# Audio front end, two attention layers and two mixture-of-experts layers

A Trainium2 kernel in raw Bass, and a series of changes to it. Each change is traced through the code, then its result is given.

The kernel takes 16 examples through an audio front end, a top-k attention layer, a mixture-of-experts layer, a feature-map attention layer and a second mixture-of-experts layer. Each engine has its own program. After the front end the tensor and vector engines walk the same sequence from `slots()`, twelve slots per batch, so that stages of different batches overlap in the eight PSUM banks. The last layer, `moe`, runs batch by batch: matrix products from `m1_up`, a Gelu on the scalar engine, a weighting in `m1_hidden` and products from `m1_down`. Named semaphores that count batches or steps order the engines, and many SBUF buffers are doubled by batch or step parity.

## The inputs

The reference program's inputs, by name, type and shape:

~~~text
x: float32 [16, 40000]
L0_tok_mel_filters: float32 [40, 51]
L0_tok_dct: float32 [13, 40]
L0_tok_w_proj: float32 [13, 192]
L0_tok_b_proj: float32 [192]
L0_attn_w_qkv: float32 [192, 576]
L0_attn_w_proj: float32 [192, 192]
L0_attn_b_proj: float32 [192]
L0_ffn_Wr: float32 [192, 8]
L0_ffn_br: float32 [8]
L0_ffn_Wgu: float32 [8, 192, 384]
L0_ffn_bgu: float32 [8, 384]
L0_ffn_Wd: float32 [8, 192, 192]
L0_ffn_bd: float32 [8, 192]
L1_attn_w_qkv: float32 [576, 192]
L1_attn_b_qkv: float32 [576]
L1_attn_w_proj: float32 [192, 192]
L1_attn_b_proj: float32 [192]
L1_attn_projection: float32 [64, 16]
L1_ffn_router_w: float32 [16, 192]
L1_ffn_w1: float32 [192, 3072]
L1_ffn_w2: float32 [3072, 192]
~~~

## The kernel

This version passes the check below. Parts that the changes do not touch are left out, as marked.

~~~python
from contextlib import ExitStack
import numpy as np
import concourse.bass as bass
from concourse import mybir
F32 = mybir.dt.float32
ALU = mybir.AluOpType
ACT = mybir.ActivationFunctionType
AX = mybir.AxisListType
B = 16
P = 125
N = 2 * P
G = 2 * B
C = 192
HEADS = 12
DH = C // HEADS
VW = DH + 1
FRAME = 100
BINS = FRAME // 2 + 1
MELS = 40
MFCC = 13
TOPK = 100
E0 = 8
# ... lines 23 to 25 left out
M = 64
EPS_LN = 1e-5
EPS_LOG = 1e-6
EPS_RELU = 1e-3
ALPHA = 1.702
LIMIT = 7.0
BIG = 3.0e38
CH = 2 * N
NCH = B * N // CH
ROUNDS = (TOPK + 7) // 8
WINDOW = 16
AIM = TOPK - WINDOW // 2 - 0.5
GUESS = 0.2833 / 2.7
FULL = 1024.0
SHIFT = (WINDOW - 0.5) / 2
EDGE = (WINDOW / 2) ** 2 - ((WINDOW - 1) / 2) ** 2
SLOPE = 1.0 / (2.7 * 193.2)
FAR = 4096.0
UH = 4
UT = 2 * UH
UNITS = 3 * B
UB = 6
class Chain:
    def __init__(self, eng, sem):
        self.eng, self.sem, self.k = eng, sem, 0
    def start(self):
        self.eng.sem_clear(self.sem)
        self.k = 0
    def mark(self, ins):
        self.k += 1
        ins.then_inc(self.sem, 1)
    def settle(self):
        if self.k:
            self.wait()
    def wait(self, but=0):
        self.eng.wait_ge(self.sem, self.k - but)
    def link(self, ins):
        self.mark(ins)
        self.wait()
def ge(eng, sem, value):
    if isinstance(value, int) and value <= 0:
        return
    eng.wait_ge(sem, value)
def batches(eng, body):
    body(0, 0, True, False)
    body(1, 1, False, False)
    with eng.Fori(2, B - 2, 2) as i:
        body(i, 0, False, False)
        body(i + 1, 1, False, False)
    body(B - 2, 0, False, False)
    body(B - 1, 1, False, True)
def unit(b, g, p, k):
    n = g - k
    bb, gg, pp = b + n // 3, n % 3, (p + n // 3) % 2
    if isinstance(bb, int) and not 0 <= bb < B:
        return None
    return bb, gg, pp, 3 * bb + gg, 3 * pp + gg
def qk_slot(u):
    return u[4] % 2
n_par = qk_slot
X_AT = 40
LG_AT = 41
COMB_AT = 46
UP_AT = 47
DOWN_AT = UP_AT + 3
END_AT = UP_AT + 15
CN_AT = END_AT + 3
CX_AT = CN_AT + 1
CQ_AT = CX_AT + 1
CF_AT = CQ_AT + 2
CC_AT = CF_AT + 6
CO_AT = CC_AT + 1
CT_AT = CO_AT + 1
CP_AT = CT_AT + 1
CEND_AT = CP_AT + 1
SLOTS = 12 * (B - 1) + CEND_AT + 1
GUS, DNS = 3, 4
RING = 4
def slots():
    for T in range(SLOTS):
        yield T, T // 12, T // 4 % 3, T % 4, T // 12 % 2
def at_slot(T, offset):
    b, rest = divmod(T - offset, 12)
    return b if rest == 0 and 0 <= b < B else None
def m0_at(T, offset):
    b, t = divmod(T - offset, 12)
    return (b, t) if 0 <= b < B else None
def has(b):
    return not isinstance(b, int) or 0 <= b < B
def build(nc, d, out):
    with ExitStack() as ctx:
        def sb(name, shape):
            return ctx.enter_context(nc.sbuf_tensor(name, shape, F32))
        def sem(name):
            return ctx.enter_context(nc.semaphore(name))
        bank = [ctx.enter_context(nc.psum_tensor(f"bank{i}", [128, 512], F32)) for i in range(8)]
# ... lines 122 to 129 left out
        def phase():
            at[0] = 0
# ... lines 132 to 174 left out
        T_LO, Y_LO, T_HI, Y_HI = range(4)
# ... lines 176 to 194 left out
        side = ctx.enter_context(nc.sbuf_tensor("side", [P, 2, 3 * UT], mybir.dt.int32))
        lost = ctx.enter_context(nc.sbuf_tensor("lost", [1, 1], mybir.dt.int32))
        badi = ctx.enter_context(nc.sbuf_tensor("badi", [1, 1], mybir.dt.int32))
# ... lines 198 to 219 left out
        rows = nc.dram_tensor("comb_rows", [2, E0, N], F32, kind="Internal").ap()
# ... lines 221 to 261 left out
        pt_ps, pt_set, pv_ps = sem("pt_ps"), sem("pt_set"), sem("pv_ps")
        rsum_set = [sem("rsum_setA"), sem("rsum_setC")]
        o_set = [sem("o_setA"), sem("o_setC")]
        ot_ps = [sem("ot_psA"), sem("ot_psC")]
        ot_set = [sem("ot_setA"), sem("ot_setC")]
        proj_ps = [sem("proj_psA"), sem("proj_psC")]
        h_set = {k: sem("h_set_" + k) for k in "ABCD"}
        lg_ps = [sem("lg_ps0"), sem("lg_ps1")]
        rt_step = sem("rt_step")
        dl_set = [sem("dl_set0"), sem("dl_set1")]
        el_set = [sem("el_set0"), sem("el_set1")]
        comb_set = [sem("comb_set0"), sem("comb_set1")]
        ct_ps = [sem("ct_ps0"), sem("ct_ps1")]
        ct_set = [sem("ct_set0"), sem("ct_set1")]
        row_set = [sem("row_set0"), sem("row_set1")]
        bc_set = sem("bc_set")
        wgu_set = [sem(f"wgu_set{i}") for i in range(GUS)]
        wdn_set = [sem(f"wdn_set{i}") for i in range(DNS)]
        ring_set = [sem(f"ring_set{i}") for i in range(RING)]
# ... lines 281 to 293 left out
        LOADS = {
            "tok": ["dct", "wtok", "dft", "mel2"],
            "a": ["iota", "ident", "a_qk", "a_v", "a_p"],
            "b": ["b_r", "b_bg", "b_bu", "b_bd"],
            "c": ["c_qk", "c_v", "c_bd", "c_p"],
            "d": ["d_r", "d_1", "d_2"],
        }
        n_loads = {k: 16 * len(v) for k, v in LOADS.items()}
        n_loads["tok"] += 32
        n_loads["c"] += 48
        MO = {0: dict(ph=1, E=E0, load="b"), 1: dict(ph=3, E=E1, load="d")}
        def ring_value(b, s):
            return 64 * b + (16, 32, 64)[s // RING]
        @block.sync
        def _(sp):
            def load_up(n):
                ge(sp, up_ps[0], n + 1 - GUS)
                s = n % 12
                for i, name in enumerate(("b_g", "b_u")):
                    sp.dma_start(wgu[:, n % GUS, i, :, :],
                                 d[name][:, :, 128 * s:128 * s + 128]).then_inc(wgu_set[n % GUS], 16)
            def load_down(n):
                ge(sp, down_ps[0], n + 1 - DNS)
                sp.dma_start(wdn[:, n % DNS, :], d["b_d"][:, n % 12, :]).then_inc(wdn_set[n % DNS], 16)
            def spread_rows(b):
                dr = rows[b % 2]
                sp.wait_ge(ct_set[0], b + 1)
                ge(sp, gc_set, 12 * (b - 1))
                sp.dma_start(dr, combT[0:E0, b % 2, :]).then_inc(row_set[0], 16)
                sp.wait_ge(row_set[0], 16 * (b + 1))
                for s in range(T0):
                    n = 12 * b + s
                    ge(sp, gc_set, n + 1 - RING)
                    dst = ring[:, s % RING, :]
                    if s < E0:
                        sp.dma_start(dst, dr[s:s + 1, :].to_broadcast([128, N])).then_inc(ring_set[s % RING], 16)
                    else:
                        for lo in (0, 1):
# ... lines 332 to 336 left out
                    if n + 1 < 12 * B:
                        load_down(n + 1)
            sp.dma_start(frames, d["frames"]).then_inc(loaded["tok"], 16)
            for k in ("tok", "a", "b", "c", "d"):
                if k == "d":
                    load_up(0)
                    load_up(1)
                    load_down(0)
                    for b in range(B):
                        spread_rows(b)
                    sp.wait_ge(h_set["B"], B)
                if k == "tok":
                    sp.dma_start(mel_tok[MELS:MELS + 1, :], d["btok"]).then_inc(loaded["tok"], 16)
                for name in LOADS[k]:
                    sp.dma_start(w[name][:], d[name]).then_inc(loaded[k], 16)
                if k == "c":
                    bias, of = w["c_bqk"], d["c_bqk"]
                    sp.dma_start(bias[:, 0:4], of).then_inc(loaded[k], 16)
                    sp.dma_start(bias[64:128, 4:8], of[0:64, :]).then_inc(loaded[k], 16)
                    sp.dma_start(bias[0:64, 4:8], of[64:128, :]).then_inc(loaded[k], 16)
        @block.gpsimd
        def _(pool):
            pool.memset(lge, 1.0)
            pool.memset(ones_col[:], 1.0)
# ... lines 361 to 368 left out
            def spread(b, p):
                pool.wait_ge(row_set[1], (b + 1) * 16)
                ge(pool, hid_set[1], (b - 1) * 12)
                pool.tensor_tensor(carrier[0:1, 1:2], carrier[0:1, 2:3], carrier[0:1, 2:3], ALU.add)
                ins = pool.partition_broadcast(cbcs[:, p, :, :].rearrange("q e n -> q (e n)"), crows)
                ins.then_inc(bc_set, 1)
            def body(b, p, first, last):
                if first:
                    spread(0, 0)
                if not last:
                    spread(b + 1, 1 - p)
            batches(pool, body)
        @block.tensor
        def _(pe):
            ident = w["ident"]
            def two_k(dst, lhs, rhs):
                for t in (0, 1):
                    ins = pe.matmul(dst, lhs(t), rhs(t), start=t == 0, stop=t == 1)
                return ins
            def transposes(src, dst):
                for t in (0, 1):
                    for half in (0, 1):
                        ins = pe.transpose(dst[:, t * N + half * P:t * N + half * P + P],
                                           src[:, half, 128 * t:128 * t + 128], ident[0:P, 0:P])
                return ins
            def x_transpose(ph, b, p, src=None):
                pe.wait_ge(xn_set[ph], b + 1)
                transposes(xn[:, p, :, :] if src is None else src, bank[0]).then_inc(xt_ps[ph], 1)
            def token_major(dst, b, p, wt, n, src=xT):
                for half in (0, 1):
                    ins = two_k(dst[0:P, half * n:half * n + n],
                                lambda t: src[:, p, t, half * P:half * P + P],
                                lambda t: wt[:, t, :])
                return ins
            pe.wait_ge(loaded["tok"], n_loads["tok"])
            pe.wait_ge(consts_set, 1)
            pe.matmul(bank[5][0:MELS, 0:C], w["dct"][:], w["wtok"][:],
                      start=True, stop=True).then_inc(w_tok_ps, 1)
            for c in range(NCH + 2):
                if c < NCH:
                    ge(pe, sq_set, c - 1)
                    pe.matmul(bank[c % 2][0:2 * BINS, 0:CH], w["dft"][:],
                              frames[:, c * CH:(c + 1) * CH], start=True, stop=True).then_inc(dft_ps, 1)
                if 1 <= c <= NCH:
                    k = c - 1
                    pe.wait_ge(sq_set, k + 1)
                    ge(pe, log_set, k)
                    pe.matmul(bank[4][0:MELS, 0:CH], w["mel2"][:], sq[:, k % 2, :],
                              start=True, stop=True).then_inc(mel_ps, 1)
                if c >= 2:
                    k = c - 2
# ... lines 420 to 427 left out
                    ins.then_inc(tok_ps, 1)
            pe.wait_ge(loaded["a"], n_loads["a"])
            pe.wait_ge(under_set, 1)
            def a_qk(u):
# ... lines 432 to 440 left out
            def a_v(b, p):
                pe.wait_ge(xt_set[0], min(b + 2, B))
                token_major(bank[0], b, p, w["a_v"], C).then_inc(v_ps, 1)
            def a_scores(u, s):
# ... lines 445 to 454 left out
            def a_flag(n):
                pe.wait_ge(bad_set, n + 1)
                ge(pe, bad_read, n)
                pe.wait_ge(qk_set, min(n + 6, UNITS))
                pe.matmul(bank[1][0:1, 2 * N:2 * N + 1], bad[:], ones_col[0:P, :],
                          start=True, stop=True).then_inc(bad_ps, 1)
# ... lines 461 to 483 left out
            def o_transpose(k, b, dst):
                pe.wait_ge(o_set[k], b + 1)
                transposes(o_sb[:], dst).then_inc(ot_ps[k], 1)
# ... lines 487 to 493 left out
            def a_proj(b):
                project(0, b, bank[0], w["a_p"])
            def route(m, b, p):
                E = MO[m]["E"]
                pe.wait_ge(xt_set[MO[m]["ph"]], b + 1)
                if m == 0:
                    token_major(bank[0], b, p, w["b_r"], E, xTb).then_inc(lg_ps[0], 1)
                else:
                    ge(pe, ct_set[1], b)
                    token_major(bank[4], b, p, w["d_r"], E).then_inc(lg_ps[1], 1)
            def comb_transpose(m, b, p):
                pe.wait_ge(comb_set[m], b + 1)
                E = MO[m]["E"]
                for half in (0, 1):
                    ins = pe.transpose(bank[4 * m][0:E, 64 + half * P:64 + half * P + P],
                                       comb[:, half, 0:E], ident[0:P, 0:P])
                ins.then_inc(ct_ps[m], 1)
            def m0_up(b, s):
                n = 12 * b + s
                pe.wait_ge(wgu_set[n % GUS], 32 * (n // GUS + 1))
                ge(pe, u_set, n)
                for i in (0, 1):
                    ins = two_k(bank[5][:, i * N:(i + 1) * N],
                                lambda t: wgu[:, n % GUS, i, t, :], lambda t: xTb[:, b % 2, t, :])
                ins.then_inc(up_ps[0], 1)
            def m0_down(b, s):
                D = bank[6]
# ... lines 521 to 547 left out
            def c_v(b):
                pe.wait_ge(xt_set[2], b + 1)
                pe.wait_ge(bad_read, min(3 * b + 13, UNITS))
                for half in (0, 1):
                    ins = two_k(bank[1][0:P, half * C:half * C + C],
                                lambda t: xTc[:, t, half * P:half * P + P], lambda t: w["c_v"][:, t, :])
                ins.then_inc(cv_ps, 1)
            def c_feature(b, u):
# ... lines 556 to 559 left out
                F = bank[7]
# ... lines 561 to 595 left out
            a_qk(unit(0, 0, 0, 0))
            pe.wait_ge(loaded["b"], n_loads["b"])
            pe.wait_ge(loaded["c"], n_loads["c"])
            pe.wait_ge(bd2_set, 1)
            for T, i, g, s, p in slots():
# ... lines 601 to 618 left out
                if b is not None:
                    pe.wait_ge(h_set["A"], b + 1)
                    x_transpose(1, b, b % 2, xnb)
                b = at_slot(T, COMB_AT)
# ... lines 623 to 641 left out
                    else:
                        project(1, b, bank[7], w["c_p"])
                if was[0]:
                    a_pv(*was)
                b = at_slot(T, LG_AT)
                if b is not None:
                    route(0, b, b % 2)
                b = at_slot(T, CX_AT)
                if b is not None:
                    pe.wait_ge(dl_set[0], min(b + 3, B))
                    x_transpose(2, b, b % 2, xnb)
                if g == 1 and s == 3 and has(i + 1):
                    ge(pe, v_set, i)
                    ge(pe, dl_set[0], i - 2)
                    ge(pe, xt_set[2], i - 4)
                    x_transpose(0, i + 1, 1 - p)
                if g == 2 and s == 0 and has(i):
                    ge(pe, dl_set[0], i - 2)
                    a_v(i, p)
                if g == 2 and s == 3 and has(i - 2):
                    ge(pe, ct_set[0], i - 2)
                    pe.wait_ge(v_set, min(i + 1, B))
                    o_transpose(0, i - 2, bank[0])
                step = m0_at(T, UP_AT)
                if step:
                    m0_up(*step)
            def m1_up(b, p, s):
                ge(pe, gelu_set, 12 * b + s - 2)
                for i in (0, 1):
                    at = 128 * (2 * s + i)
                    ins = two_k(bank[1 + s % 3][:, i * N:(i + 1) * N],
                                lambda t: w["d_1"][:, t, at:at + 128], lambda t: xT[:, p, t, :])
                ins.then_inc(up_ps[1], 1)
            def m1_down(b, p, s):
                D = bank[5 + p]
                if s == 0:
                    ge(pe, h_set["D"], b - 1)
                pe.wait_ge(hid_set[1], 12 * b + s + 1)
                for i in (0, 1):
                    for half in (0, 1):
                        ins = pe.matmul(D[0:P, half * C:(half + 1) * C],
                                        hid[:, s % 2, i, half * P:half * P + P], w["d_2"][:, 2 * s + i, :],
                                        start=(s == 0 and i == 0 and half == 0),
                                        stop=(s == 11 and i == 1), skip_group_check=True)
                ins.then_inc(down_ps[1], 1)
            def moe():
                pe.wait_ge(loaded["d"], n_loads["d"])
                def body(b, p, first, last):
                    if first:
                        x_transpose(3, 0, 0)
                        route(1, 0, 0)
                        comb_transpose(1, 0, 0)
                    for s in range(12):
                        m1_up(b, p, s)
                        if s >= 2:
                            m1_down(b, p, s - 2)
                        elif not first:
                            m1_down(b - 1, 1 - p, 10 + s)
                        if not last:
                            if s == 1:
                                x_transpose(3, b + 1, 1 - p)
                            if s == 2:
                                route(1, b + 1, 1 - p)
                            if s == 6:
                                comb_transpose(1, b + 1, 1 - p)
                batches(pe, body)
                m1_down(B - 1, 1, 10)
                m1_down(B - 1, 1, 11)
            moe()
        @block.scalar
        def _(sc):
            sc.wait_ge(consts_set, 1)
            for c in range(NCH + 1):
# ... lines 715 to 719 left out
                if c >= 1:
# ... lines 721 to 723 left out
                    sc.activation(lge[0:MELS, k % 2, :], bank[4][0:MELS, 0:CH], ACT.Ln,
                                  bias=c_log[0:MELS, :]).then_inc(log_set, 1)
            def norm_std(ph):
                sc.wait_ge(stat_set[ph], B)
                sc.activation(std[:], mv[ph][:, :, 1:2], ACT.Sqrt, bias=c_ln[0:P, :]).then_inc(std_set[ph], 1)
            def x_copy(ph, b, p, users, dst=xT):
                sc.wait_ge(xt_ps[ph], b + 1)
                for s, v in users:
                    ge(sc, s, v)
                sc.copy(dst[:, p, 0, :], bank[0][:, 0:N])
                sc.copy(dst[:, p, 1, :], bank[0][:, N:2 * N]).then_inc(xt_set[ph], 1)
            def o_copy(k, b, src):
                sc.wait_ge(ot_ps[k], b + 1)
                if k == 0:
                    ge(sc, proj_ps[1], b - 3)
                else:
                    sc.wait_ge(proj_ps[0], min(b + 4, B))
                sc.copy(oT[:, 0, :], src[:, 0:N])
                sc.copy(oT[:, 1, :], src[:, N:2 * N]).then_inc(ot_set[k], 1)
# ... lines 743 to 750 left out
            def a_v(b, p):
                sc.wait_ge(v_ps, b + 1)
                ge(sc, pv_ps, 12 * (b - 1))
                for half in (0, 1):
                    ins = sc.copy(vaug[:, p, half, :, 0:DH],
                                  bank[0][0:P, half * C:(half + 1) * C].rearrange("p (a d) -> p a d", a=HEADS))
                ins.then_inc(v_set, 1)
# ... lines 758 to 785 left out
            def a_pt(u, s):
                n = u[3]
                sc.wait_ge(pt_ps, UH * n + s + 1)
                ge(sc, pv_ps, UH * n + s - 1)
                sc.copy(pT[:, s % 2, :, :].rearrange("p g n -> p (g n)"),
                        bank[3][0:P, 0:2 * N]).then_inc(pt_set, 1)
# ... lines 792 to 801 left out
            def ct_copy(m, b, p):
                E = MO[m]["E"]
# ... lines 804 to 808 left out
            def send_row(b, p):
                sc.wait_ge(ct_set[1], b + 1)
                ge(sc, bc_set, b)
                sc.dma_start(crows, combT[0:E1, p, :]).then_inc(row_set[1], 16)
            def store(b, p):
                sc.wait_ge(h_set["D"], b + 1)
                sc.dma_start(out[b], osb[:, p, :, :]).then_inc(stored[p], 16)
            def r_exp(m, b):
                E = MO[m]["E"]
                sc.wait_ge(dl_set[m], b + 1)
                sc.activation(el[:, :, 0:E], dl[:, :, 0:E], ACT.Exp).then_inc(el_set[m], 1)
            def b_std(b):
                sc.wait_ge(stat_set[1], b + 1)
                ge(sc, rstd_set[1], b)
                sc.activation(std[:, 2 * b:2 * b + 2, :], mv[1][:, 2 * b:2 * b + 2, 1:2], ACT.Sqrt,
                              bias=c_ln[0:P, :]).then_inc(std_set[1], 1)
            def c_std(b):
                sc.wait_ge(stat_set[2], b + 1)
                sc.activation(std[:, 2 * b:2 * b + 2, :], mv[2][:, 2 * b:2 * b + 2, 1:2], ACT.Sqrt,
                              bias=c_ln[0:P, :]).then_inc(std_set[2], 1)
            def c_x_copy(b):
                sc.wait_ge(xt_ps[2], b + 1)
                ge(sc, cq_ps, 2 * b)
                ge(sc, cv_ps, b)
                sc.copy(xTc[:, 0, :], bank[0][:, 0:N])
                sc.copy(xTc[:, 1, :], bank[0][:, N:2 * N]).then_inc(xt_set[2], 1)
# ... lines 835 to 848 left out
            def m0_tanh(b, s):
                n = 12 * b + s
                sc.wait_ge(gate_set, n + 1)
                ge(sc, act_set, n - 1)
                sc.activation(tanh[:, s % 2, :], gate[:, s % 2, :], ACT.Tanh,
                              scale=ALPHA / 2).then_inc(tanh_set, 1)
# ... lines 855 to 909 left out
            def moe():
                norm_std(3)
                def body(b, p, first, last):
                    if first:
                        x_copy(3, 0, 0, [])
                        r_exp(1, 0)
                        ct_copy(1, 0, 0)
                        send_row(0, 0)
                    for s in range(12):
                        sc.wait_ge(up_ps[1], 12 * b + s + 1)
                        ge(sc, hid_set[1], 12 * b + s - 1)
                        sc.activation(gl[:, s % 2, :, :].rearrange("p i n -> p (i n)"),
                                      bank[1 + s % 3][:, 0:2 * N],
                                      ACT.Gelu_apprx_tanh).then_inc(gelu_set, 1)
                        if s == 9 and not first:
                            store(b - 1, 1 - p)
                        if not last:
                            if s == 1:
                                x_copy(3, b + 1, 1 - p, [(up_ps[1], 12 * b)])
                            if s == 3:
                                r_exp(1, b + 1)
                            if s == 6:
# ... lines 932 to 939 left out
        def _(dv):
            dv.memset(xn[:, :, :, C:256], 0.0)
            dv.memset(xnb[:, :, C:256], 0.0)
            dv.memset(o_sb[:, :, C:256], 0.0)
            dv.drain()
            dv.memset(xn[:, :, :, C:C + 1], 1.0)
            dv.memset(xnb[:, :, C:C + 1], 1.0)
            dv.memset(o_sb[:, :, C:C + 1], 1.0).then_inc(under_set, 1)
            dv.wait_ge(consts_set, 1)
            stats = Chain(dv, stat_step)
            def carry():
                dv.memset(carrier[0:1, 0:1], 0.0)
            def statistics(ph, b):
                for half in (0, 1):
                    stats.mark(dv.bn_stats(st6[:, half, :], hb[:, half, :]))
                stats.wait()
                for half in (0, 1):
                    stats.mark(dv.bn_aggr(mvb[:, half, :], st6[:, half, :]))
                stats.wait()
                dv.tensor_copy(mv[ph][:, bass.ds(2 * b, 2), :], mvb[:]).then_inc(stat_set[ph], 1)
            def norm_rstd(ph):
                dv.wait_ge(std_set[ph], 1)
                dv.reciprocal(rstd[ph][:], std[:]).then_inc(rstd_set[ph], 1)
                dv.wait_ge(rstd_set[ph], 1)
            def normalise(ph, b, p):
                ge(dv, xt_ps[ph], b - 1)
                for half in (0, 1):
                    g = 2 * b + half
                    ins = dv.tensor_scalar(xn[:, p, half, 0:C], h[:, g, :], mv[ph][:, g, 0:1],
                                           rstd[ph][:, g, :], ALU.subtract, ALU.mult)
                ins.then_inc(xn_set[ph], 1)
            def add_to_h(ph, b, acc, ready, value, hs):
                dv.wait_ge(ready, value)
                hv = h[:, 2 * b:2 * b + 2, :].rearrange("p g c -> p (g c)")
                dv.tensor_tensor(hv, hv, acc[0:P, 0:2 * C], ALU.add).then_inc(hs, 1)
                stats.start()
                dv.wait_ge(hs, b + 1)
                ge(dv, stat_set[ph], b)
                for half in (0, 1):
                    stats.mark(dv.bn_stats(sums[ph - 1][:, half, :], h[:, 2 * b + half, :]))
                stats.wait()
                for half in (0, 1):
                    ins = dv.bn_aggr(mv[ph][:, 2 * b + half, :], sums[ph - 1][:, half, :])
                ins.then_inc(stat_set[ph], 1)
            dv.wait_ge(w_tok_ps, 1)
            dv.tensor_copy(mel_tok[0:MELS, :], bank[5][0:MELS, 0:C]).then_inc(w_tok_set, 1)
            for k in range(NCH):
                dv.wait_ge(tok_ps, k + 1)
                for j in (0, 1):
                    stats.start()
                    stats.link(dv.tensor_copy(hb[:].rearrange("p g c -> p (g c)"), bank[6 + j][0:P, 0:2 * C]))
                    dv.tensor_copy(h[:, 4 * k + 2 * j:4 * k + 2 * j + 2, :], hb[:]).then_inc(tok_set, 1)
                    statistics(0, 2 * k + j)
            dv.wait_ge(loaded["b"], n_loads["b"])
            dv.wait_ge(loaded["c"], n_loads["c"])
            dv.tensor_scalar(bhalf[:], w["c_bqk"][:], float(DH) ** -0.25, None, ALU.mult).then_inc(bhalf_set, 1)
            dv.tensor_scalar(bup1[:], w["b_bu"][:], 1.0, None, ALU.add).then_inc(bup1_set, 1)
            dv.tensor_scalar(bd2[:], w["b_bd"][:], 2.0, None, ALU.mult).then_inc(bd2_set, 1)
            norm_rstd(0)
            flag = dv.alloc_register("flag")
            top, full = Chain(dv, top_step), Chain(dv, full_step)
            scale = float(DH) ** -0.5
            def a_steps(b, g, p):
# ... lines 1003 to 1010 left out
                begun = period - 1
                dv.wait_ge(start_set, min(begun, UNITS) if isinstance(b, int) else begun)
                ge(dv, step_set, period - 2)
                carry()
                top.settle()
                top.start()
                def flat(x):
                    return x.rearrange("p k t -> p (k t)")
# ... lines 1019 to 1036 left out
                top.link(dv.tensor_tensor(width, width, inverse, ALU.mult))
                dv.tensor_tensor(flat(thr[:, q, 1:4, :]), t, width, ALU.add).then_inc(step_set, 1)
            def a_start_and_rank(u, r):
                top.settle()
# ... lines 1041 to 1060 left out
                if u:
                    top.mark(dv.memset(end[:, Y_LO, :], FAR))
                    top.mark(dv.memset(end[:, Y_HI, :], -FAR))
                    top.wait(but=5 if r else 2)
                    top.mark(dv.scalar_tensor_tensor(way, s_sb[:, ub, :, N], -1.0 / N, mx, ALU.mult, ALU.add))
                if r:
                    top.wait(but=3 if u else 0)
                    top.mark(dv.tensor_scalar(tied[:, four + two:2 * four], tied[:, four:four + two], 0.0, None,
                                              ALU.is_equal, ALU.add, accum_out=ties[:]))
# ... lines 1070 to 1073 left out
                if u:
                    top.wait(but=3 if r else 0)
                    top.mark(dv.scalar_tensor_tensor(first, way, GUESS - 1.0, mx, ALU.mult, ALU.add))
                    top.mark(dv.tensor_scalar(nmx[:, ub, :], mx, -scale, None, ALU.mult))
                if r:
                    top.wait(but=2 if u else 0)
                    top.mark(dv.tensor_scalar(spots[:], places, limit, None, ALU.is_ge, ALU.add, accum_out=outside))
                if u:
                    top.wait(but=2 if r else 1)
                    top.mark(dv.scalar_tensor_tensor(end[:, T_LO, :], way, -FAR * SLOPE, first, ALU.mult, ALU.add))
                if r:
                    top.wait(but=1 if u else 0)
                    ge(dv, bad_ps, nr)
                    dv.scalar_tensor_tensor(bad[:], outside, FULL, ties[:],
                                            ALU.mult, ALU.add).then_inc(bad_set, 1)
                if u:
                    top.wait()
                    dv.scalar_tensor_tensor(end[:, T_HI, :], way, FAR * SLOPE, first,
                                            ALU.mult, ALU.add).then_inc(start_set, 1)
            def a_flag(u):
                n = u[3]
                dv.wait_ge(bad_ps, n + 1)
                dv.tensor_copy(badi[:], bank[1][0:1, 2 * N:2 * N + 1]).then_inc(bad_read, 1)
            def a_load_flag(u):
                dv.wait_ge(bad_read, u[3] + 1)
                dv.reg_load(flag, badi[0:1, 0:1])
# ... lines 1100 to 1127 left out
            def a_hot(u):
                m = n_par(u)
                top.settle()
                top.start()
                top.link(dv.tensor_tensor(hot[:], w["iota"][:].rearrange("p (o i) -> p o i", o=1).to_broadcast([P, UT, 16]),
                                          rank[:, m, :].rearrange("p (t o) -> p t o", o=1).to_broadcast([P, UT, 16]),
                                          ALU.is_equal))
# ... lines 1135 to 1151 left out
            def a_picked(u, s):
                top.wait()
                top.mark(dv.tensor_tensor(picked, hot[:, 2 * s - 2:2 * s + 2, :], m16, ALU.mult))
            def a_thresholds(u, s):
                top.wait()
                top.mark(dv.tensor_reduce(kth[:, 2 * s - 2:2 * s + 2], picked, AX.X, ALU.add))
            def a_keep(u, s):
                n, ub = u[3:]
                top.wait()
                dv.wait_ge(e_set, UH * n + s + 1)
                ge(dv, pt_ps, UH * n + s - 1)
                for half in (0, 1):
                    t = 2 * s + half
                    ins = dv.scalar_tensor_tensor(p_sb[:, s % 2, half, :], s_sb[:, ub, t, 0:N],
                                                  kth[:, t:t + 1], e_sb[:, s % 2, half, :],
                                                  ALU.is_ge, ALU.mult)
                ins.then_inc(p_set, 1)
            def divide(k, b, src, ready, value):
                dv.wait_ge(ready, value)
                if k == 0:
                    ge(dv, ot_ps[1], b - 3)
                else:
                    dv.wait_ge(ot_ps[0], min(b + 4, B))
                v = src[0:P, 0:2 * HEADS * VW].rearrange("p (g a w) -> p g a w", g=2, a=HEADS)
                dv.reciprocal(rsum[:], v[:, :, :, DH:VW]).then_inc(rsum_set[k], 1)
                dv.wait_ge(rsum_set[k], b + 1)
                dv.tensor_tensor(o_sb[:, :, 0:C].rearrange("p g (a d) -> p g a d", a=HEADS), v[:, :, :, 0:DH],
                                 rsum[:].to_broadcast([P, 2, HEADS, DH]),
                                 ALU.mult).then_inc(o_set[k], 1)
            normalise(0, 0, 0)
            top.start()
            for x, v in ((thr, 0.0), (signs, 0.0), (ends, 1.0)):
                top.mark(dv.memset(x, v))
            top.wait()
            def router(m, b, steps):
                E = MO[m]["E"]
                steps.start()
                dv.wait_ge(lg_ps[m], b + 1)
                steps.link(dv.tensor_copy(lg[:, :, 0:E],
                                          bank[4 * m][0:P, 0:2 * E].rearrange("p (g e) -> p g e", g=2)))
                for half in (0, 1):
                    steps.mark(dv.max(r8[:, half, :], lg[:, half, 0:E]))
                steps.wait()
                if m == 0:
                    steps.link(dv.tensor_copy(t8[:, :, 0:2], r8[:, :, 0:2]))
                best = t8 if m == 0 else r8
                dv.tensor_tensor(dl[:, :, 0:E], lg[:, :, 0:E], r8[:, :, 0:1].to_broadcast([P, 2, E]),
                                 ALU.subtract).then_inc(dl_set[m], 1)
                for half in (0, 1):
                    steps.mark(dv.match_replace(rep[:, half, 0:16], best[:, half, :], lg[:, half, 0:16], BIG))
                steps.wait()
            def router_weights(m, b, steps):
                E = MO[m]["E"]
# ... lines 1205 to 1214 left out
                dv.tensor_tensor(comb[:, :, 0:E], em[:, :, 0:E],
                                 rden[:].to_broadcast([P, 2, E]), ALU.mult).then_inc(comb_set[m], 1)
            def b_normalise(b):
                dv.wait_ge(std_set[1], b + 1)
                ge(dv, xt_ps[1], b)
                ge(dv, xt_ps[2], b - 2)
                dv.reciprocal(rstd[1][:, 2 * b:2 * b + 2, :], std[:, 2 * b:2 * b + 2, :]).then_inc(rstd_set[1], 1)
                dv.wait_ge(rstd_set[1], b + 1)
                for half in (0, 1):
# ... lines 1224 to 1227 left out
            def c_normalise(b):
                dv.wait_ge(std_set[2], b + 1)
                dv.wait_ge(xt_ps[1], min(b + 3, B))
                dv.reciprocal(rstd[2][:, 2 * b:2 * b + 2, :], std[:, 2 * b:2 * b + 2, :]).then_inc(rstd_set[2], 1)
                dv.wait_ge(rstd_set[2], b + 1)
                for half in (0, 1):
# ... lines 1234 to 1237 left out
            def c_feature(b, u):
                dv.wait_ge(f_ps, 6 * b + u + 1)
                F = bank[7]
# ... lines 1241 to 1246 left out
                else:
                    if u == 3:
                        ge(dv, ctx_ps, b)
                    dst, src = kp[:, (u - 3) // 2, 0:512], F[0:P, 0:512]
                dv.tensor_scalar(dst, src, 0.0, EPS_RELU, ALU.max, ALU.add).then_inc(f_set, 1)
            def c_context(b):
                dv.wait_ge(ctx_ps, b + 1)
                ge(dv, co_ps, b)
                v = bank[7][:, 0:HEADS * VW].rearrange("q (t i w) -> q t i w", t=HEADS // 2, i=2)
                for i in (0, 1):
                    ins = dv.tensor_copy(cbd[64 * i:64 * i + 64, :, i * VW:(i + 1) * VW],
                                         v[64 * i:64 * i + 64, :, i, :])
                ins.then_inc(ctx_set, 1)
            def m0_first(b, s):
                n = 12 * b + s
                U = bank[5]
                dv.wait_ge(up_ps[0], n + 1)
                ge(dv, gc_set, n - 1)
                ge(dv, tanh_set, n - 1)
                dv.tensor_scalar(gate[:, s % 2, :], U[:, 0:N], w["b_bg"][:, s:s + 1], LIMIT,
                                 ALU.add, ALU.min).then_inc(gate_set, 1)
                ge(dv, hid_set[0], n - 1)
                dv.tensor_scalar(up[:, s % 2, :], U[:, N:2 * N], bup1[:, s:s + 1], LIMIT + 1.0,
                                 ALU.add, ALU.min).then_inc(u_set, 1)
            def m0_weigh(b, s):
                n = 12 * b + s
                dv.wait_ge(gate_set, n + 1)
                dv.wait_ge(ring_set[s % RING], ring_value(b, s))
                ge(dv, act_set, n - 1)
                dv.tensor_tensor(gc[:, s % 2, :], gate[:, s % 2, :], ring[:, s % RING, :],
                                 ALU.mult).then_inc(gc_set, 1)
            def m0_act(b, s):
                n = 12 * b + s
# ... lines 1280 to 1282 left out
                dv.scalar_tensor_tensor(act[:, s % 2, :], tanh[:, s % 2, :], 1.0, gc[:, s % 2, :],
                                        ALU.add, ALU.mult).then_inc(act_set, 1)
            def m0_hidden(b, s):
                n = 12 * b + s
                dv.wait_ge(act_set, n + 1)
                dv.wait_ge(u_set, n + 1)
                ge(dv, down_ps[0], n - 1)
                dv.scalar_tensor_tensor(hid0[:, s % 2, :], up[:, s % 2, :], 1.0 - LIMIT,
                                        act[:, s % 2, :], ALU.max, ALU.mult).then_inc(hid_set[0], 1)
            routing = Chain(dv, rt_step)
            for T, i, g, s, p in slots():
                old, last = unit(i, g, p, 5), unit(i, g, p, 6)
                was, new = m0_at(T, UP_AT + 2), m0_at(T, UP_AT + 1)
                if s == 0 and old:
                    a_load_flag(old)
                if new:
                    m0_first(*new)
                step = m0_at(T, CF_AT + 1)
                if step:
                    b, t = step
                    if t < 6:
                        c_feature(b, t)
                    elif t == 6:
                        c_context(b)
                    elif t == 7:
                        divide(1, b, bank[7], co_ps, b + 1)
                b = at_slot(T, CEND_AT)
                if b is not None:
                    add_to_h(3, b, bank[7], proj_ps[1], b + 1, h_set["C"])
                if s == 0:
                    if last:
                        a_keep(last, 3)
                    a_steps(i, g, p)
                    if old:
                        a_full(old)
                        a_hot(old)
                if s == 2 and old:
                    a_keep(old, 1)
                b = at_slot(T, END_AT)
                if b is not None:
                    add_to_h(2, b, bank[6], down_ps[0], 12 * b + 12, h_set["B"])
                b = at_slot(T, LG_AT + 1)
                if b is not None:
                    router(0, b, routing)
                if g == 2 and s == 2 and has(i - 2):
                    divide(0, i - 2, bank[4], pv_ps, 12 * (i - 1))
                if old:
                    a_top(old, s)
                    if s % 2:
                        a_picked(old, s)
                if was:
                    m0_act(*was)
                if old and s % 2:
# ... lines 1336 to 1359 left out
            def m1_hidden(b, p, s):
                dv.wait_ge(gelu_set, 12 * b + s + 1)
                ge(dv, down_ps[1], 12 * b + s - 1)
                if s == 0:
# ... lines 1364 to 1366 left out
                else:
                    c = cbcs[:, p, 4 + s:5 + s, :].to_broadcast([128, 2, N])
                dv.tensor_tensor(hid[:, s % 2, :, :], gl[:, s % 2, :, :], c, ALU.mult).then_inc(hid_set[1], 1)
            def finish(b, p):
                dv.wait_ge(down_ps[1], 12 * b + 12)
                ge(dv, stored[p], 8 * (b - p))
                dv.tensor_tensor(osb[:, p, :, :].rearrange("p g c -> p (g c)"),
                                 h[:, bass.ds(2 * b, 2), :].rearrange("p g c -> p (g c)"),
                                 bank[5 + p][0:P, 0:2 * C], ALU.add).then_inc(h_set["D"], 1)
            def moe():
                norm_rstd(3)
                steps = Chain(dv, rt_step)
                def body(b, p, first, last):
                    if first:
                        normalise(3, 0, 0)
# ... lines 1382 to 1397 left out
def _pack(a, bias=None):
    z = np.zeros((256, a.shape[1]), a.dtype)
    z[:a.shape[0]] = a
    if bias is not None:
        z[a.shape[0]] = bias
    return z.reshape(2, 128, -1).transpose(1, 0, 2)
def _dft():
    n = np.arange(FRAME)
    window = 0.54 - 0.46 * np.cos(2.0 * np.pi * n / (FRAME - 1))
    angle = 2.0 * np.pi * np.outer(n, np.arange(BINS)) / FRAME
    return [(f(angle) * window[:, None]).astype(np.float32) for f in (np.cos, np.sin)]
def _moe_order():
    e = np.arange(E0)[:, None] * C
    return np.concatenate([(e + np.arange(128)).ravel(), (e + np.arange(128, C)).ravel()])
def kernel(x, L0_tok_mel_filters, L0_tok_dct, L0_tok_w_proj, L0_tok_b_proj, L0_attn_w_qkv,
# ... lines 1413 to 1426 left out
    a["iota"] = np.tile(np.arange(16, dtype=np.float32), (P, 1))
# ... lines 1428 to 1461 left out
    for name, v in a.items():
        arrays["in_" + name] = np.ascontiguousarray(v)
        aps[name] = nc.dram_tensor("in_" + name, v.shape, F32, kind="ExternalInput").ap()
    y = nc.dram_tensor("out_h", (B, P, 2, C), F32, kind="ExternalOutput").ap()
# ... lines 1466 to 1469 left out
~~~

## The check

Each version is built for the chip and then run in the instruction-level simulator with its race detector on. The run must end, and the outputs must be finite and agree with the reference within bounds. A version can fail by a data race (a PSUM bank conflict among them), a semaphore race, a deadlock, NaN or inf, wrong values, a read of memory that it has not written, or a refusal by the build. The simulator fills memory that was never written with NaN and refuses most reads of bytes that still belong to an earlier tile.

## Change 1, to the kernel above

This one passes the check and is taken as given; a later change starts from it.

~~~diff
--- before.py
+++ after.py
@@ -301,7 +301,10 @@
         n_loads = {k: 16 * len(v) for k, v in LOADS.items()}
         n_loads["tok"] += 32
         n_loads["c"] += 48
+        n_loads["d"] += 32
         MO = {0: dict(ph=1, E=E0, load="b"), 1: dict(ph=3, E=E1, load="d")}
+        def m1_bank(s):
+            return bank[(1, 2, 3, 7)[s % 4]]
         def ring_value(b, s):
             return 64 * b + (16, 32, 64)[s // RING]
         @block.sync
@@ -348,7 +351,15 @@
                 if k == "tok":
                     sp.dma_start(mel_tok[MELS:MELS + 1, :], d["btok"]).then_inc(loaded["tok"], 16)
                 for name in LOADS[k]:
-                    sp.dma_start(w[name][:], d[name]).then_inc(loaded[k], 16)
+                    if name == "d_1":
+                        dst, of = w["d_1"], d["d_1"]
+                        sp.dma_start(dst[:, 0, :], of[:, 0, :]).then_inc(loaded[k], 16)
+                        for lo in (0, 1):
+                            half = dst[64 * lo:64 * lo + 64, 1, :].rearrange("p (t x n) -> p t x n", x=2, n=256)
+                            sp.dma_start(half[:, :, lo, :], of[0:64, 1, :].rearrange(
+                                "p (t x n) -> p t x n", x=2, n=256)[:, :, lo, :]).then_inc(loaded[k], 16)
+                    else:
+                        sp.dma_start(w[name][:], d[name]).then_inc(loaded[k], 16)
                 if k == "c":
                     bias, of = w["c_bqk"], d["c_bqk"]
                     sp.dma_start(bias[:, 0:4], of).then_inc(loaded[k], 16)
@@ -665,13 +676,23 @@
                 step = m0_at(T, UP_AT)
                 if step:
                     m0_up(*step)
-            def m1_up(b, p, s):
-                ge(pe, gelu_set, 12 * b + s - 2)
-                for i in (0, 1):
-                    at = 128 * (2 * s + i)
-                    ins = two_k(bank[1 + s % 3][:, i * N:(i + 1) * N],
-                                lambda t: w["d_1"][:, t, at:at + 128], lambda t: xT[:, p, t, :])
-                ins.then_inc(up_ps[1], 1)
+            def m1_up(b, p, j):
+                ge(pe, gelu_set, 12 * b + 2 * j - 2)
+                X, Y = (m1_bank(2 * j + x) for x in (0, 1))
+                def product(U, x, i, k):
+                    tile = 4 * j + 2 * x + i
+                    lo = 0 if k == 0 else 64 * x
+                    hi = 128 if k == 0 else lo + 64
+                    return pe.matmul(U[:, i * N:(i + 1) * N], w["d_1"][lo:hi, k, 128 * tile:128 * tile + 128],
+                                     xT[lo:hi, p, k, :], start=k == 0 and i == 0, stop=k == 1,
+                                     skip_group_check=True)
+                for U, x in ((X, 0), (Y, 1)):
+                    for i in (0, 1):
+                        product(U, x, i, 0)
+                product(X, 0, 0, 1)
+                product(Y, 1, 0, 1)
+                product(X, 0, 1, 1).then_inc(up_ps[1], 1)
+                product(Y, 1, 1, 1).then_inc(up_ps[1], 1)
             def m1_down(b, p, s):
                 D = bank[5 + p]
                 if s == 0:
@@ -691,18 +712,19 @@
                         x_transpose(3, 0, 0)
                         route(1, 0, 0)
                         comb_transpose(1, 0, 0)
-                    for s in range(12):
-                        m1_up(b, p, s)
-                        if s >= 2:
-                            m1_down(b, p, s - 2)
-                        elif not first:
-                            m1_down(b - 1, 1 - p, 10 + s)
+                    for j in range(6):
+                        m1_up(b, p, j)
+                        for s in (2 * j - 2, 2 * j - 1):
+                            if s >= 0:
+                                m1_down(b, p, s)
+                            elif not first:
+                                m1_down(b - 1, 1 - p, 12 + s)
                         if not last:
-                            if s == 1:
+                            if j == 0:
                                 x_transpose(3, b + 1, 1 - p)
-                            if s == 2:
+                            if j == 1:
                                 route(1, b + 1, 1 - p)
-                            if s == 6:
+                            if j == 3:
                                 comb_transpose(1, b + 1, 1 - p)
                 batches(pe, body)
                 m1_down(B - 1, 1, 10)
@@ -919,7 +941,7 @@
                         sc.wait_ge(up_ps[1], 12 * b + s + 1)
                         ge(sc, hid_set[1], 12 * b + s - 1)
                         sc.activation(gl[:, s % 2, :, :].rearrange("p i n -> p (i n)"),
-                                      bank[1 + s % 3][:, 0:2 * N],
+                                      m1_bank(s)[:, 0:2 * N],
                                       ACT.Gelu_apprx_tanh).then_inc(gelu_set, 1)
                         if s == 9 and not first:
                             store(b - 1, 1 - p)
@@ -967,6 +989,9 @@
                     g = 2 * b + half
                     ins = dv.tensor_scalar(xn[:, p, half, 0:C], h[:, g, :], mv[ph][:, g, 0:1],
                                            rstd[ph][:, g, :], ALU.subtract, ALU.mult)
+                    if ph == 3:
+                        ins = dv.tensor_scalar(xn[:, p, half, C:256], h[:, g, 128:C], mv[ph][:, g, 0:1],
+                                               rstd[ph][:, g, :], ALU.subtract, ALU.mult)
                 ins.then_inc(xn_set[ph], 1)
             def add_to_h(ph, b, acc, ready, value, hs):
                 dv.wait_ge(ready, value)
~~~

## Change 2, to the kernel above

This one passes the check and is taken as given; a later change starts from it.

~~~diff
--- before.py
+++ after.py
@@ -268,6 +268,7 @@
         h_set = {k: sem("h_set_" + k) for k in "ABCD"}
         lg_ps = [sem("lg_ps0"), sem("lg_ps1")]
         rt_step = sem("rt_step")
+        lg_read = sem("lg_read")
         dl_set = [sem("dl_set0"), sem("dl_set1")]
         el_set = [sem("el_set0"), sem("el_set1")]
         comb_set = [sem("comb_set0"), sem("comb_set1")]
@@ -648,15 +649,15 @@
                     route(0, b, b % 2)
                 b = at_slot(T, CX_AT)
                 if b is not None:
-                    pe.wait_ge(dl_set[0], min(b + 3, B))
+                    pe.wait_ge(lg_read, min(b + 3, B))
                     x_transpose(2, b, b % 2, xnb)
                 if g == 1 and s == 3 and has(i + 1):
                     ge(pe, v_set, i)
-                    ge(pe, dl_set[0], i - 2)
+                    ge(pe, lg_read, i - 2)
                     ge(pe, xt_set[2], i - 4)
                     x_transpose(0, i + 1, 1 - p)
                 if g == 2 and s == 0 and has(i):
-                    ge(pe, dl_set[0], i - 2)
+                    ge(pe, lg_read, i - 2)
                     a_v(i, p)
                 if g == 2 and s == 3 and has(i - 2):
                     ge(pe, ct_set[0], i - 2)
@@ -949,14 +950,14 @@
             stats = Chain(dv, stat_step)
             def carry():
                 dv.memset(carrier[0:1, 0:1], 0.0)
-            def statistics(ph, b):
+            def token_statistics(b):
                 for half in (0, 1):
                     stats.mark(dv.bn_stats(st6[:, half, :], hb[:, half, :]))
                 stats.wait()
                 for half in (0, 1):
                     stats.mark(dv.bn_aggr(mvb[:, half, :], st6[:, half, :]))
                 stats.wait()
-                dv.tensor_copy(mv[ph][:, bass.ds(2 * b, 2), :], mvb[:]).then_inc(stat_set[ph], 1)
+                dv.tensor_copy(mv[0][:, bass.ds(2 * b, 2), :], mvb[:]).then_inc(stat_set[0], 1)
             def norm_rstd(ph):
                 dv.wait_ge(std_set[ph], 1)
                 dv.reciprocal(rstd[ph][:], std[:]).then_inc(rstd_set[ph], 1)
@@ -968,12 +969,18 @@
                     ins = dv.tensor_scalar(xn[:, p, half, 0:C], h[:, g, :], mv[ph][:, g, 0:1],
                                            rstd[ph][:, g, :], ALU.subtract, ALU.mult)
                 ins.then_inc(xn_set[ph], 1)
+            def add_experts(b):
+                dv.wait_ge(down_ps[0], 12 * b + 12)
+                hv = h[:, 2 * b:2 * b + 2, :].rearrange("p g c -> p (g c)")
+                dv.tensor_tensor(hv, hv, bank[6][0:P, 0:2 * C], ALU.add).then_inc(h_set["B"], 1)
             def add_to_h(ph, b, acc, ready, value, hs):
                 dv.wait_ge(ready, value)
                 hv = h[:, 2 * b:2 * b + 2, :].rearrange("p g c -> p (g c)")
                 dv.tensor_tensor(hv, hv, acc[0:P, 0:2 * C], ALU.add).then_inc(hs, 1)
+                statistics(ph, b)
+            def statistics(ph, b):
                 stats.start()
-                dv.wait_ge(hs, b + 1)
+                dv.wait_ge(h_set[" ABC"[ph]], b + 1)
                 ge(dv, stat_set[ph], b)
                 for half in (0, 1):
                     stats.mark(dv.bn_stats(sums[ph - 1][:, half, :], h[:, 2 * b + half, :]))
@@ -989,7 +996,7 @@
                     stats.start()
                     stats.link(dv.tensor_copy(hb[:].rearrange("p g c -> p (g c)"), bank[6 + j][0:P, 0:2 * C]))
                     dv.tensor_copy(h[:, 4 * k + 2 * j:4 * k + 2 * j + 2, :], hb[:]).then_inc(tok_set, 1)
-                    statistics(0, 2 * k + j)
+                    token_statistics(2 * k + j)
             dv.wait_ge(loaded["b"], n_loads["b"])
             dv.wait_ge(loaded["c"], n_loads["c"])
             dv.tensor_scalar(bhalf[:], w["c_bqk"][:], float(DH) ** -0.25, None, ALU.mult).then_inc(bhalf_set, 1)
@@ -1187,8 +1194,13 @@
                 E = MO[m]["E"]
                 steps.start()
                 dv.wait_ge(lg_ps[m], b + 1)
-                steps.link(dv.tensor_copy(lg[:, :, 0:E],
-                                          bank[4 * m][0:P, 0:2 * E].rearrange("p (g e) -> p g e", g=2)))
+                ins = dv.tensor_copy(lg[:, :, 0:E],
+                                     bank[4 * m][0:P, 0:2 * E].rearrange("p (g e) -> p g e", g=2))
+                if m == 0:
+                    ins.then_inc(lg_read, 1)
+                    dv.wait_ge(lg_read, b + 1)
+                else:
+                    steps.link(ins)
                 for half in (0, 1):
                     steps.mark(dv.max(r8[:, half, :], lg[:, half, 0:E]))
                 steps.wait()
@@ -1295,6 +1307,12 @@
                 was, new = m0_at(T, UP_AT + 2), m0_at(T, UP_AT + 1)
                 if s == 0 and old:
                     a_load_flag(old)
+                b = at_slot(T, LG_AT + 1)
+                if b is not None:
+                    router(0, b, routing)
+                ended = at_slot(T, END_AT)
+                if ended is not None:
+                    add_experts(ended)
                 if new:
                     m0_first(*new)
                 step = m0_at(T, CF_AT + 1)
@@ -1306,6 +1324,8 @@
                         c_context(b)
                     elif t == 7:
                         divide(1, b, bank[7], co_ps, b + 1)
+                if ended is not None:
+                    statistics(2, ended)
                 b = at_slot(T, CEND_AT)
                 if b is not None:
                     add_to_h(3, b, bank[7], proj_ps[1], b + 1, h_set["C"])
@@ -1318,12 +1338,6 @@
                         a_hot(old)
                 if s == 2 and old:
                     a_keep(old, 1)
-                b = at_slot(T, END_AT)
-                if b is not None:
-                    add_to_h(2, b, bank[6], down_ps[0], 12 * b + 12, h_set["B"])
-                b = at_slot(T, LG_AT + 1)
-                if b is not None:
-                    router(0, b, routing)
                 if g == 2 and s == 2 and has(i - 2):
                     divide(0, i - 2, bank[4], pv_ps, 12 * (i - 1))
                 if old:
~~~

## Change 3, on top of change 2

~~~diff
--- before.py
+++ after.py
@@ -649,7 +649,7 @@
                     route(0, b, b % 2)
                 b = at_slot(T, CX_AT)
                 if b is not None:
-                    pe.wait_ge(lg_read, min(b + 3, B))
+                    pe.wait_ge(dl_set[0], min(b + 3, B))
                     x_transpose(2, b, b % 2, xnb)
                 if g == 1 and s == 3 and has(i + 1):
                     ge(pe, v_set, i)
~~~

Before `x_transpose(2, b, b % 2, xnb)`, the tensor engine waits on `dl_set[0]` instead of `lg_read`, for the same count. Two things are to be checked: whether `dl_set[0]` reaching `min(b + 3, B)` implies that `router` has finished reading the logits in `bank[0]`, and whether `router` can raise `dl_set[0]` to that count while the tensor engine is held there.

In `router` with `m` of 0, the logits in `bank[0]` are read by the `dv.tensor_copy` into `lg`, which carries `lg_read`, and `dv.wait_ge(lg_read, b + 1)` holds the vector engine until that copy has finished. Only then come the two `dv.max`, `steps.wait()`, the linked copy into `t8` and the `ALU.subtract` that carries `dl_set[m]`, which reads `lg` and `r8`. Each batch adds one to each semaphore, so `dl_set[0]` at `min(b + 3, B)` stands for that many finished copies out of `bank[0]`.

`CX_AT` is 66, so the hold stands at slot 12b + 66. The newest router it needs is that of batch b + 2, or 15 at the end. Its logits come from `route(0, ...)`, issued no later than slot 12(b + 2) + 41 = 12b + 65. The version it starts from already needs the vector engine to reach that router's copy. From the copy to the subtraction the waits are on `lg_read` and `rt_step`, which the vector engine's own instructions raise, so the count arrives while the tensor engine stands still.

Verdict: it passes the check.

Result: the version passed the check.

## Change 4, on top of change 1

~~~diff
--- before.py
+++ after.py
@@ -689,9 +689,9 @@
                 for U, x in ((X, 0), (Y, 1)):
                     for i in (0, 1):
                         product(U, x, i, 0)
-                product(X, 0, 0, 1)
                 product(Y, 1, 0, 1)
-                product(X, 0, 1, 1).then_inc(up_ps[1], 1)
+                product(X, 0, 1, 1)
+                product(X, 0, 0, 1).then_inc(up_ps[1], 1)
                 product(Y, 1, 1, 1).then_inc(up_ps[1], 1)
             def m1_down(b, p, s):
                 D = bank[5 + p]
~~~

The last four products of `m1_up` are reordered, so that both for `X` run between the two for `Y`, with `i` of 1 before 0 in `X`. Two things are to be checked: whether each `up_ps[1]` increment follows every product into the bank it announces, and whether neighbouring products that use different row halves of the array write different PSUM banks.

`m1_up` sends four products into `X`: `i` of 0 and 1 with `k` of 0, then `i` of 1 and 0 with `k` of 1. The first `up_ps[1]` increment sits on `product(X, 0, 0, 1)`, the last of these, and the second on `product(Y, 1, 1, 1)`, the last into `Y`. The TensorE page of the Trainium skill states that matmuls complete in program order. Counts 12b + 2j + 1 and 12b + 2j + 2 therefore announce whole banks, as `sc.wait_ge(up_ps[1], 12 * b + s + 1)` assumes. Each `k` of 1 product adds only into the columns of its own `i`, so swapping `i` changes no sum.

For `k` of 1 the row half is `lo = 64 * x`; `X` is passed with 0 and `Y` with 1. By `m1_bank`, `X` is `bank[1]` or `bank[3]` and `Y` is `bank[2]` or `bank[7]`, so in these products rows 0 to 63 and rows 64 to 127 never share a bank. The two neighbouring products into `X` use the same half. `product(Y, 1, 1, 0)`, ahead of `product(Y, 1, 0, 1)`, spans all 128 rows and is no second row tile of that mode.

Verdict: it passes the check.

Result: the version passed the check.

## Change 5, on top of change 4

~~~diff
--- before.py
+++ after.py
@@ -355,9 +355,9 @@
                         dst, of = w["d_1"], d["d_1"]
                         sp.dma_start(dst[:, 0, :], of[:, 0, :]).then_inc(loaded[k], 16)
                         for lo in (0, 1):
-                            half = dst[64 * lo:64 * lo + 64, 1, :].rearrange("p (t x n) -> p t x n", x=2, n=256)
+                            half = dst[64 * lo:64 * lo + 64, 1, :].rearrange("p (t i n) -> p t i n", i=2, n=128)
                             sp.dma_start(half[:, :, lo, :], of[0:64, 1, :].rearrange(
-                                "p (t x n) -> p t x n", x=2, n=256)[:, :, lo, :]).then_inc(loaded[k], 16)
+                                "p (t i n) -> p t i n", i=2, n=128)[:, :, lo, :]).then_inc(loaded[k], 16)
                     else:
                         sp.dma_start(w[name][:], d[name]).then_inc(loaded[k], 16)
                 if k == "c":
@@ -681,7 +681,7 @@
                 X, Y = (m1_bank(2 * j + x) for x in (0, 1))
                 def product(U, x, i, k):
                     tile = 4 * j + 2 * x + i
-                    lo = 0 if k == 0 else 64 * x
+                    lo = 0 if k == 0 else 64 * i
                     hi = 128 if k == 0 else lo + 64
                     return pe.matmul(U[:, i * N:(i + 1) * N], w["d_1"][lo:hi, k, 128 * tile:128 * tile + 128],
                                      xT[lo:hi, p, k, :], start=k == 0 and i == 0, stop=k == 1,
~~~

The row half used for each second-half product now follows `i` instead of `x`, and the `d_1` loads place 128-column tiles to match. Two things are to be checked: whether each `w["d_1"]` slice that `product` reads is the one its load wrote in those partitions, and whether products on different row halves that can overlap in the array always write different PSUM banks.

Column `128 * tile` with `tile = 4 * j + 2 * x + i` is 256 * (2j + x) + 128 * i. The new load splits columns as `"p (t i n) -> p t i n"` with `n=128` and puts those whose `i` equals `lo` into partitions from `64 * lo`. `product` reads that column from partitions starting at `64 * i`, so each slice is the one that was written there. Its rows are channels 128 to 191, which `xT[64:128, p, 1, :]` also holds through `xn[:, p, half, C:256]`.

The last four products go to `Y`, `X`, `X`, `Y` with `i` of 0, 1, 0, 1, and so use rows 0 to 63, 64 to 127, 0 to 63 and 64 to 127. The neighbouring two into `X` are on opposite halves. At `j` of 0, `X` is `bank[1]`; each writes 128 partitions by 250 columns, and no wait separates them. The PSUM page of the Trainium skill states that writes from different row tiles of one tiling mode into one bank and quadrant collide; disjoint columns do not help. The products into `Y` also use both halves, but the second of them is issued after this pair, so `bank[1]` is met first.

Verdict: it fails with a data race.

Result: the version failed with a data race.

~~~text
PsumBankConflict: PSUM bank conflict (core 0): PE WRITE(bank1) and the earlier PE WRITE(bank1) both use PSUM bank 1, partitions 0-31, and nothing orders them: the earlier instruction is PE instruction #4753 and engine PE is only synchronized with PE instructions through #4745. PSUM collision: two Tensor Engine matmuls from different row tiles (stationary operands at SBUF partitions 64 and 0, tiling mode 64x128) write the same PSUM bank quadrant (partitions 0-127 and 0-127) without ordering. The PE array runs different row tiles of one tiling mode concurrently; on trn2 this is NRT error 1004 (PSUM_COLLISION) at 4 or more fp32 columns per matmul and silently wrong sums at 1-2 columns. Order the two with a semaphore wait, or put them on different banks. (neuron-cc's scheduler fences such pairs, in a pass concourse does not run; Tile serializes the accesses to each PSUM bank.)
[cut]
~~~
